# Ten selected features instead of eleven with an even split per tile, first-tile transposes moved into the table prelude, deeper id-row and output staging, and an early ScalarE warm-up

A Trainium2 kernel in raw Bass, reviewed for correctness before it was run.

## The reference

~~~python
import numpy as np
import jax
import jax.numpy as jnp
def _softmax(x, axis=-1):
    return jax.nn.softmax(x, axis=axis)
def _gelu(x):
    return jax.nn.gelu(x, approximate=True)
def _silu(x):
    return jax.nn.silu(x)
def _sigmoid(x):
    return jax.nn.sigmoid(x)
def _layernorm(x, axis=-1, eps=1e-05):
    m = jnp.mean(x, axis=axis, keepdims=True)
    v = jnp.var(x, axis=axis, keepdims=True)
    return (x - m) / jnp.sqrt(v + eps)
def _scatter_add(tgt, idx, src, axis=0):
    return tgt.at[idx].add(src)
def _segment_sum(src, seg, n):
    return jax.ops.segment_sum(src, seg, n)
kernel_name = 'mk_dlrm_tower_d1_rec_r8_cec4bd'
def setup_inputs(seed: int=0):
    np.random.seed(seed)
    _w = jnp.asarray
    def _rec_inputs():
        import jax
        import jax.numpy as jnp
        _tk = jax.random.key(seed)
        dense_ctx = jax.random.normal(jax.random.fold_in(_tk, 190), (2048, 16), jnp.float32)
        ids = jnp.stack([jax.random.randint(jax.random.fold_in(_tk, 200 + f), (2048,), 0, v, jnp.int32) for f, v in enumerate([1000, 12500, 1000, 1000, 1250, 12500, 125000, 1000, 1250, 12500, 1000, 1000, 1250, 1000, 12500, 12500, 1000, 1000, 12500, 1000, 1000, 1000, 1000, 1000, 1000, 12500, 12500, 12500, 1000, 1000, 1000, 1000])], axis=1)
        tbl_0 = 0.05 * jax.random.normal(jax.random.fold_in(_tk, 500 + 0), (1000, 128), jnp.float32)
        tbl_1 = 0.05 * jax.random.normal(jax.random.fold_in(_tk, 500 + 1), (12500, 128), jnp.float32)
        tbl_2 = 0.05 * jax.random.normal(jax.random.fold_in(_tk, 500 + 2), (1000, 128), jnp.float32)
        tbl_3 = 0.05 * jax.random.normal(jax.random.fold_in(_tk, 500 + 3), (1000, 128), jnp.float32)
        tbl_4 = 0.05 * jax.random.normal(jax.random.fold_in(_tk, 500 + 4), (1250, 128), jnp.float32)
        tbl_5 = 0.05 * jax.random.normal(jax.random.fold_in(_tk, 500 + 5), (12500, 128), jnp.float32)
        tbl_6 = 0.05 * jax.random.normal(jax.random.fold_in(_tk, 500 + 6), (125000, 128), jnp.float32)
        tbl_7 = 0.05 * jax.random.normal(jax.random.fold_in(_tk, 500 + 7), (1000, 128), jnp.float32)
        tbl_8 = 0.05 * jax.random.normal(jax.random.fold_in(_tk, 500 + 8), (1250, 128), jnp.float32)
        tbl_9 = 0.05 * jax.random.normal(jax.random.fold_in(_tk, 500 + 9), (12500, 128), jnp.float32)
        tbl_10 = 0.05 * jax.random.normal(jax.random.fold_in(_tk, 500 + 10), (1000, 128), jnp.float32)
        tbl_11 = 0.05 * jax.random.normal(jax.random.fold_in(_tk, 500 + 11), (1000, 128), jnp.float32)
        tbl_12 = 0.05 * jax.random.normal(jax.random.fold_in(_tk, 500 + 12), (1250, 128), jnp.float32)
        tbl_13 = 0.05 * jax.random.normal(jax.random.fold_in(_tk, 500 + 13), (1000, 128), jnp.float32)
        tbl_14 = 0.05 * jax.random.normal(jax.random.fold_in(_tk, 500 + 14), (12500, 128), jnp.float32)
        tbl_15 = 0.05 * jax.random.normal(jax.random.fold_in(_tk, 500 + 15), (12500, 128), jnp.float32)
        tbl_16 = 0.05 * jax.random.normal(jax.random.fold_in(_tk, 500 + 16), (1000, 128), jnp.float32)
        tbl_17 = 0.05 * jax.random.normal(jax.random.fold_in(_tk, 500 + 17), (1000, 128), jnp.float32)
        tbl_18 = 0.05 * jax.random.normal(jax.random.fold_in(_tk, 500 + 18), (12500, 128), jnp.float32)
        tbl_19 = 0.05 * jax.random.normal(jax.random.fold_in(_tk, 500 + 19), (1000, 128), jnp.float32)
        tbl_20 = 0.05 * jax.random.normal(jax.random.fold_in(_tk, 500 + 20), (1000, 128), jnp.float32)
        tbl_21 = 0.05 * jax.random.normal(jax.random.fold_in(_tk, 500 + 21), (1000, 128), jnp.float32)
        tbl_22 = 0.05 * jax.random.normal(jax.random.fold_in(_tk, 500 + 22), (1000, 128), jnp.float32)
        tbl_23 = 0.05 * jax.random.normal(jax.random.fold_in(_tk, 500 + 23), (1000, 128), jnp.float32)
        tbl_24 = 0.05 * jax.random.normal(jax.random.fold_in(_tk, 500 + 24), (1000, 128), jnp.float32)
        tbl_25 = 0.05 * jax.random.normal(jax.random.fold_in(_tk, 500 + 25), (12500, 128), jnp.float32)
        tbl_26 = 0.05 * jax.random.normal(jax.random.fold_in(_tk, 500 + 26), (12500, 128), jnp.float32)
        tbl_27 = 0.05 * jax.random.normal(jax.random.fold_in(_tk, 500 + 27), (12500, 128), jnp.float32)
        tbl_28 = 0.05 * jax.random.normal(jax.random.fold_in(_tk, 500 + 28), (1000, 128), jnp.float32)
        tbl_29 = 0.05 * jax.random.normal(jax.random.fold_in(_tk, 500 + 29), (1000, 128), jnp.float32)
        tbl_30 = 0.05 * jax.random.normal(jax.random.fold_in(_tk, 500 + 30), (1000, 128), jnp.float32)
        tbl_31 = 0.05 * jax.random.normal(jax.random.fold_in(_tk, 500 + 31), (1000, 128), jnp.float32)
        _rk = jax.random.fold_in(_tk, 7)
        W_top1 = 0.0441942 * jax.random.normal(jax.random.fold_in(_tk, 801), (512, 512), jnp.float32)
        W_top2 = 0.0441942 * jax.random.normal(jax.random.fold_in(_tk, 802), (512, 256), jnp.float32)
        W_top3 = 0.0625 * jax.random.normal(jax.random.fold_in(_tk, 803), (256, 1), jnp.float32)
        b_top1 = jnp.zeros((512,), jnp.float32)
        b_top2 = jnp.zeros((256,), jnp.float32)
        return (dense_ctx, ids, tbl_0, tbl_1, tbl_2, tbl_3, tbl_4, tbl_5, tbl_6, tbl_7, tbl_8, tbl_9, tbl_10, tbl_11, tbl_12, tbl_13, tbl_14, tbl_15, tbl_16, tbl_17, tbl_18, tbl_19, tbl_20, tbl_21, tbl_22, tbl_23, tbl_24, tbl_25, tbl_26, tbl_27, tbl_28, tbl_29, tbl_30, tbl_31, W_top1, b_top1, W_top2, b_top2, W_top3)
    dense_ctx, ids, tbl_0, tbl_1, tbl_2, tbl_3, tbl_4, tbl_5, tbl_6, tbl_7, tbl_8, tbl_9, tbl_10, tbl_11, tbl_12, tbl_13, tbl_14, tbl_15, tbl_16, tbl_17, tbl_18, tbl_19, tbl_20, tbl_21, tbl_22, tbl_23, tbl_24, tbl_25, tbl_26, tbl_27, tbl_28, tbl_29, tbl_30, tbl_31, W_top1, b_top1, W_top2, b_top2, W_top3 = _rec_inputs()
    def _L0_rec_setup():
        import jax, jax.numpy as jnp
        import numpy as np
        B, F, D = (2048, 32, 128)
        key = jax.random.key(seed)
        inputs = jax.random.normal(key, (B, F, D), dtype=jnp.float32)
        return {'inputs': inputs}
    _L0_rec_all = _L0_rec_setup()
    _L0_rec_in = {k: v for k, v in _L0_rec_all.items() if k in ()}
    del _L0_rec_all
    return {'dense_ctx': dense_ctx, 'ids': ids, 'tbl_0': tbl_0, 'tbl_1': tbl_1, 'tbl_2': tbl_2, 'tbl_3': tbl_3, 'tbl_4': tbl_4, 'tbl_5': tbl_5, 'tbl_6': tbl_6, 'tbl_7': tbl_7, 'tbl_8': tbl_8, 'tbl_9': tbl_9, 'tbl_10': tbl_10, 'tbl_11': tbl_11, 'tbl_12': tbl_12, 'tbl_13': tbl_13, 'tbl_14': tbl_14, 'tbl_15': tbl_15, 'tbl_16': tbl_16, 'tbl_17': tbl_17, 'tbl_18': tbl_18, 'tbl_19': tbl_19, 'tbl_20': tbl_20, 'tbl_21': tbl_21, 'tbl_22': tbl_22, 'tbl_23': tbl_23, 'tbl_24': tbl_24, 'tbl_25': tbl_25, 'tbl_26': tbl_26, 'tbl_27': tbl_27, 'tbl_28': tbl_28, 'tbl_29': tbl_29, 'tbl_30': tbl_30, 'tbl_31': tbl_31, 'W_top1': W_top1, 'b_top1': b_top1, 'W_top2': W_top2, 'b_top2': b_top2, 'W_top3': W_top3}
def reference(dense_ctx, ids, tbl_0, tbl_1, tbl_2, tbl_3, tbl_4, tbl_5, tbl_6, tbl_7, tbl_8, tbl_9, tbl_10, tbl_11, tbl_12, tbl_13, tbl_14, tbl_15, tbl_16, tbl_17, tbl_18, tbl_19, tbl_20, tbl_21, tbl_22, tbl_23, tbl_24, tbl_25, tbl_26, tbl_27, tbl_28, tbl_29, tbl_30, tbl_31, W_top1, b_top1, W_top2, b_top2, W_top3):
    import jax
    import jax.numpy as jnp
    def _L0_rec_ref(inputs):
        import jax, jax.numpy as jnp
        import numpy as np
        B, F, D = (2048, 32, 128)
        dot_products = jnp.einsum('bfd,bgd->bfg', inputs, inputs)
        num_feas = inputs.shape[1]
        iu, ju = jnp.triu_indices(num_feas, k=1)
        return dot_products[:, iu, ju]
    e = jnp.stack([tbl_0[ids[:, 0]], tbl_1[ids[:, 1]], tbl_2[ids[:, 2]], tbl_3[ids[:, 3]], tbl_4[ids[:, 4]], tbl_5[ids[:, 5]], tbl_6[ids[:, 6]], tbl_7[ids[:, 7]], tbl_8[ids[:, 8]], tbl_9[ids[:, 9]], tbl_10[ids[:, 10]], tbl_11[ids[:, 11]], tbl_12[ids[:, 12]], tbl_13[ids[:, 13]], tbl_14[ids[:, 14]], tbl_15[ids[:, 15]], tbl_16[ids[:, 16]], tbl_17[ids[:, 17]], tbl_18[ids[:, 18]], tbl_19[ids[:, 19]], tbl_20[ids[:, 20]], tbl_21[ids[:, 21]], tbl_22[ids[:, 22]], tbl_23[ids[:, 23]], tbl_24[ids[:, 24]], tbl_25[ids[:, 25]], tbl_26[ids[:, 26]], tbl_27[ids[:, 27]], tbl_28[ids[:, 28]], tbl_29[ids[:, 29]], tbl_30[ids[:, 30]], tbl_31[ids[:, 31]]], axis=1)
    z = _L0_rec_ref(e)
    z = z.reshape(z.shape[0], -1)
    h = jnp.concatenate([z, dense_ctx], axis=1)
    h = jnp.maximum(h @ W_top1 + b_top1, 0.0)
    h = jnp.maximum(h @ W_top2 + b_top2, 0.0)
    y = h @ W_top3
    return y
_drawn_inputs = setup_inputs
def setup_inputs(seed=0):
    import zlib
    import numpy as np
    out = dict(_drawn_inputs(seed))
    spreads = {'b_top1': (0.0, 0.1), 'b_top2': (0.0, 0.1)}
    factors = {}
    for name, (base, spread) in spreads.items():
        noise = np.random.default_rng([zlib.crc32(name.encode()), seed]).standard_normal(out[name].shape)
        drawn = base * np.exp(spread * noise) if base else spread * noise
        out[name] = jnp.asarray(drawn.astype(out[name].dtype))
    for name, factor in factors.items():
        out[name] = (out[name] * factor).astype(out[name].dtype)
    return out
~~~

## The kernel before

This version passed the check below.

~~~python
from contextlib import ExitStack
import concourse.bass as bass
from concourse import mybir
F32 = mybir.dt.float32
F32R = mybir.dt.float32r
I32 = mybir.dt.int32
ALU = mybir.AluOpType
ACT = mybir.ActivationFunctionType
P = 128
N_FEAT = 32
N_DENSE = 16
HALF = N_FEAT // 2
N_SEL = 11
SEL_ROWS = 1000
SEL_K = 8
SEL_P = SEL_ROWS // SEL_K
K_HALF = SEL_K // 2
N_GATH = N_FEAT - N_SEL
CHUNK = 4
CHUNKS = [(c, min(CHUNK, N_GATH - c)) for c in range(0, N_GATH, CHUNK)]
NC = len(CHUNKS)
PAIR_TILES = 2
SEL_IN_STEP = (N_SEL - N_SEL // 2, N_SEL // 2)
PAIR = PAIR_TILES * P
ROW_SLOTS = 2
RAW_SLOTS = 8
def feature_slots(shapes):
    small = [f for f in range(N_FEAT) if shapes[f][0] == SEL_ROWS]
    selected = small[:N_SEL]
    return selected, [f for f in range(N_FEAT) if f not in selected]
def weight_rows(slots):
    def pair(a, b):
        i, j = sorted((slots[a], slots[b]))
        return i * N_FEAT - i * (i + 1) // 2 + j - i - 1
    n_pairs = N_FEAT * (N_FEAT - 1) // 2
    rows = []
    for g in range(HALF):
        for f in range(N_FEAT):
            h = f - HALF
            if f < HALF:
                rows.append(pair(f, g + HALF))
            elif h < g:
                rows.append(pair(f, g + HALF))
            elif h > g:
                rows.append(pair(g, h))
            else:
                rows.append(n_pairs + g)
    return rows
def dlrm_tower(nc, dense, ids, ids_selected, tables_selected, tables_gathered,
               w1, b1, w2, b2, w3, identity, row_numbers, upper_mask, out):
    n_samples = ids.shape[0]
    n_tiles = n_samples // P
    n_loops = (n_tiles - 2) // 4
    h1_n, h2_n = w2.shape
    K1, K2, K3 = w1.shape[0] // P, h1_n // P, h2_n // P
    assert n_tiles == 4 * n_loops + 4 and NC >= max(SEL_IN_STEP) and NC == 6
    with ExitStack() as ctx:
        def sb(name, shape, dt=F32):
            return ctx.enter_context(nc.sbuf_tensor(name, shape, dt))
        def psum(name, shape, dt=F32):
            return ctx.enter_context(nc.psum_tensor(name, shape, dt))
        def sem(name):
            return ctx.enter_context(nc.semaphore(name))
        rows_T = sb("rows_T", [P, 4, P, N_FEAT])
        table_hi = sb("table_hi", [P, N_SEL, SEL_K, P], F32R)
        table_lo = sb("table_lo", [P, N_SEL, SEL_K, P], F32R)
        gathered = sb("gathered", [P, 2, N_GATH, P])
        onehot = sb("onehot", [P, 2, K_HALF, PAIR], F32R)
        id_rows = sb("id_rows", [P, ROW_SLOTS, PAIR], I32)
        tile_ids = sb("tile_ids", [P, 4, N_GATH], I32)
        dense_sb = sb("dense_sb", [P, n_tiles, N_DENSE])
        ident = sb("ident", [P, P])
        row_no = sb("row_no", [P, SEL_K])
        mask = sb("mask", [P, HALF, HALF], I32)
        pairs = sb("pairs", [P, N_FEAT, N_FEAT])
        w1_sb = sb("w1_sb", [P, K1, h1_n])
        w2_sb = sb("w2_sb", [P, K2, h2_n])
        w3_sb = sb("w3_sb", [P, K3])
        b1_sb = sb("b1_sb", [P, K2])
        b2_sb = sb("b2_sb", [P, K3])
        x0 = sb("x0", [P, K1, P])
        x1 = sb("x1", [P, K2, P])
        x2 = sb("x2", [P, K3, P])
        y_sb = sb("y_sb", [1, P])
        raw_at = rows_T[:, 2:4, :, :].rearrange("p t s f -> p (t s f)")
        def raw(f):
            at = (f % RAW_SLOTS) * SEL_K * P
            return raw_at[0:SEL_P, at:at + SEL_K * P]
        rows_ps = psum("rows_ps", [P, 2, CHUNK, P])
        sel_ps = psum("sel_ps", [P, 2, 2, PAIR])
        gram_ps = psum("gram_ps", [P, P // 4, N_FEAT])
        x01_ps = psum("x01_ps", [P, K1, P])
        x2_ps = psum("x2_ps", [P, 4, P])
        row_no_in = sem("row_no_in")
        consts_in = sem("consts_in")
        weights_in = sem("weights_in")
        table_in = [sem(f"table_in{f}") for f in range(N_SEL)]
        id_row_in = [sem(f"id_row_in{s}") for s in range(ROW_SLOTS)]
        tile_ids_in = [sem(f"tile_ids_in{s}") for s in range(4)]
        chunk_in = [[sem(f"chunk_in{b}_{c}") for c in range(NC)] for b in range(2)]
        hi_ready = sem("hi_ready")
        table_ready = sem("table_ready")
        onehot_ready = sem("onehot_ready")
        onehot_used = sem("onehot_used")
        sel_moved = sem("sel_moved")
        chunk_turned = sem("chunk_turned")
        chunk_moved = sem("chunk_moved")
        gram_done = sem("gram_done")
        gram_read = sem("gram_read")
        pairs_merged = sem("pairs_merged")
        pairs_ready = sem("pairs_ready")
        x0_done = sem("x0_done")
        x0_ready = sem("x0_ready")
        x1_done = sem("x1_done")
        x1_ready = sem("x1_ready")
        x2_done = sem("x2_done")
        x2_ready = sem("x2_ready")
        y_done = sem("y_done")
        y_ready = sem("y_ready")
        out_stored = sem("out_stored")
        def count(i, a, per_tile=1, more=0):
            return i * (4 * per_tile) + (per_tile * a + more)
        def selection(i, a, e):
            return i, 2 * N_SEL, N_SEL * (1 + a // 2) + (SEL_IN_STEP[0] if a % 2 else 0) + e
        def wait_count(engine, semaphore, value):
            if not isinstance(value, int) or value > 0:
                engine.wait_ge(semaphore, value)
        block = ctx.enter_context(nc.Block())
        @block.sync
        def _(sp):
            def load_id_row(i, q_step, q):
                slot, f, pair = q % ROW_SLOTS, q % N_SEL, q // N_SEL
                if q >= ROW_SLOTS:
                    sp.wait_ge(onehot_ready, i * (2 * q_step) + 2 * (q - ROW_SLOTS + 1))
                column = i * (q_step // N_SEL * PAIR) + pair * PAIR
                sp.dma_start(id_rows[:, slot, :],
                             ids_selected[f:f + 1, bass.ds(column, PAIR)].to_broadcast([P, PAIR])
                             ).then_inc(id_row_in[slot], 16)
            sp.dma_start(row_no[:, :], row_numbers).then_inc(row_no_in, 16)
            sp.dma_start(raw(0), tables_selected[0]).then_inc(table_in[0], 16)
            load_id_row(0, 0, 0)
            load_id_row(0, 0, 1)
            sp.dma_start(raw(1), tables_selected[1]).then_inc(table_in[1], 16)
            sp.dma_start(ident[:, :], identity).then_inc(consts_in, 16)
            sp.dma_start(mask[:, :, :], upper_mask).then_inc(consts_in, 16)
            sp.dma_start(dense_sb[:, :, :], dense.rearrange("(t p) k -> p t k", p=P)).then_inc(consts_in, 16)
            for f in range(2, N_SEL):
                load_id_row(0, 0, f)
                if f >= RAW_SLOTS:
                    sp.wait_ge(table_ready, f - RAW_SLOTS + 1)
                sp.dma_start(raw(f), tables_selected[f]).then_inc(table_in[f], 16)
            for src, dst in ((w1.rearrange("(k p) n -> p k n", p=P), w1_sb[:, :, :]),
                             (w2.rearrange("(k p) n -> p k n", p=P), w2_sb[:, :, :]),
                             (w3, w3_sb[:, :]), (b1, b1_sb[:, :]), (b2, b2_sb[:, :])):
                sp.dma_start(dst, src).then_inc(weights_in, 16)
            def step(i, a):
                for e in range(SEL_IN_STEP[a % 2]):
                    load_id_row(*selection(i, a, e))
            step(0, 0)
            step(0, 1)
            with sp.Fori(0, n_loops) as i:
                for a in range(2, 6):
                    step(i, a)
            sp.wait_ge(out_stored, n_tiles * 16)
        @block.gpsimd
        def _(pool):
            def gather_tile(i, a):
                pool.wait_ge(tile_ids_in[a % 4], i * 16 + 16 * (a // 4 + 1))
                for c, (first, n) in enumerate(CHUNKS):
                    if not (isinstance(i, int) and 4 * i + a < 2):
                        pool.wait_ge(chunk_turned, count(i, a - 2, NC, c + 1))
                    pool.nop(nofuse=True)
                    for g in range(first, first + n):
                        slot_id = tile_ids[:, a % 4, g:g + 1]
                        nc.gpsimd.indirect_dma_start(
                            gathered[:, a % 2, g, :], None, tables_gathered[g],
                            bass.IndirectOffsetOnAxis(ap=slot_id, axis=0)).then_inc(chunk_in[a % 2][c], 16)
            gather_tile(0, 0)
            gather_tile(0, 1)
            with pool.Fori(0, n_loops) as i:
                for a in range(2, 6):
                    gather_tile(i, a)
            gather_tile(n_loops, 2)
            gather_tile(n_loops, 3)
        @block.tensor
        def _(pe):
            def turn_chunk(i, a, c):
                first, n = CHUNKS[c]
                pe.wait_ge(chunk_in[a % 2][c], (i * 2 + (a // 2 + 1)) * (16 * n))
                if not (isinstance(i, int) and NC * (4 * i + a) + c < 2):
                    pe.wait_ge(chunk_moved, count(i, a, NC, c - 1))
                for g in range(n):
                    last = nc.tensor.transpose(rows_ps[:, c % 2, g, :], gathered[:, a % 2, first + g, :],
                                               ident[:, :])
                last.then_inc(chunk_turned, 1)
            def select(i, q_step, q):
                f = q % N_SEL
                for h in range(2):
                    pe.wait_ge(onehot_ready, i * (2 * q_step) + 2 * q + h + 1)
                    if h == 0 and q >= 2:
                        pe.wait_ge(sel_moved, i * q_step + q - 1)
                    for kk in range(K_HALF):
                        k = h * K_HALF + kk
                        for part in (table_hi, table_lo):
                            last = nc.tensor.matmul(sel_ps[:, q % 2, 0, :], part[0:SEL_P, f, k, :],
                                                    onehot[0:SEL_P, h, kk, :],
                                                    start=(k == 0 and part is table_hi),
                                                    stop=(k == SEL_K - 1 and part is table_lo))
                    last.then_inc(onehot_used, 1)
            def gram(i, a):
                pe.wait_ge(chunk_moved, count(i, a, NC, NC))
                pe.wait_ge(sel_moved, (i * 2 + (a // 2 + 1)) * N_SEL)
                wait_count(pe, gram_read, count(i, a))
                for s in range(P // 4):
                    for j in range(4):
                        rows = rows_T[:, a % 4, j * (P // 4) + s, :]
                        last = nc.tensor.matmul(gram_ps[32 * j:32 * j + 32, s, :], rows, rows,
                                                start=True, stop=True)
                last.then_inc(gram_done, 1)
            def turn_pairs(i, a):
                pe.wait_ge(pairs_ready, count(i, a, 1, 1))
                wait_count(pe, x1_ready, count(i, a))
                for k in range(K1):
                    g = HALF + k * (P // N_FEAT)
                    last = nc.tensor.transpose(x01_ps[:, k, :],
                                               pairs[:, g:g + P // N_FEAT, :].rearrange("p g f -> p (g f)"),
                                               ident[:, :])
                last.then_inc(x0_done, 1)
            def layer1(i, a):
                pe.wait_ge(x0_ready, count(i, a, 1, 1))
                for n in range(K2):
                    for k in range(K1):
                        last = nc.tensor.matmul(x01_ps[:, n, :], w1_sb[:, k, n * P:(n + 1) * P], x0[:, k, :],
                                                start=(k == 0), stop=(k == K1 - 1))
                last.then_inc(x1_done, 1)
            def layer2(i, a):
                pe.wait_ge(x1_ready, count(i, a, 1, 1))
                wait_count(pe, y_ready, count(i, a))
                for n in range(K3):
                    for k in range(K2):
                        last = nc.tensor.matmul(x2_ps[:, n, :], w2_sb[:, k, n * P:(n + 1) * P], x1[:, k, :],
                                                start=(k == 0), stop=(k == K2 - 1))
                last.then_inc(x2_done, 1)
            def layer3(i, a):
                pe.wait_ge(x2_ready, count(i, a, 1, 1))
                for k in range(K3):
                    last = nc.tensor.matmul(x2_ps[0:1, K3, :], w3_sb[:, k:k + 1], x2[:, k, :],
                                            start=(k == 0), stop=(k == K3 - 1))
                last.then_inc(y_done, 1)
            def step(i, a, selections=True, turn=True, rest=True):
                parts = ([gram], [turn_pairs], [layer1], [layer2], [layer3], [])
                n_selections = SEL_IN_STEP[a % 2] if selections else 0
                for n in range(NC):
                    if turn:
                        turn_chunk(i, a, n)
                    if n < n_selections:
                        select(*selection(i, a, n))
                    if rest:
                        for part in parts[n]:
                            part(i, a - 1)
            for f in range(N_SEL):
                pe.wait_ge(table_ready, f + 1)
                select(0, 0, f)
            pe.wait_ge(consts_in, 48)
            step(0, 0, rest=False)
            pe.wait_ge(weights_in, 80)
            step(0, 1)
            with pe.Fori(0, n_loops) as i:
                for a in range(2, 6):
                    step(i, a)
            step(n_loops, 2, selections=False)
            step(n_loops, 3, selections=False)
            step(n_loops, 4, selections=False, turn=False)
        @block.scalar
        def _(act):
            def load_tile_ids(i, a):
                act.dma_start(tile_ids[:, a % 4, :], ids[bass.ds(count(i, a, P), P), :]
                              ).then_inc(tile_ids_in[a % 4], 16)
            def move_chunk(i, a, c):
                first, n = CHUNKS[c]
                act.wait_ge(chunk_turned, count(i, a, NC, c + 1))
                nc.scalar.activation(
                    rows_T[:, a % 4, :, N_SEL + first:N_SEL + first + n],
                    rows_ps[:, c % 2, 0:n, :].rearrange("p f s -> p s f"), ACT.Copy).then_inc(chunk_moved, 1)
            def move_selection(i, q_step, q, pair_place):
                act.wait_ge(onehot_used, i * (2 * q_step) + 2 * q + 2)
                nc.scalar.activation(
                    rows_T[:, 2 * pair_place:2 * pair_place + 2, :, q % N_SEL].rearrange("p t s -> p (t s)"),
                    sel_ps[:, q % 2, 0, :], ACT.Copy).then_inc(sel_moved, 1)
            def move_x0(i, a):
                act.wait_ge(x0_done, count(i, a, 1, 1))
                wait_count(act, x1_done, count(i, a))
                nc.scalar.activation(x0[:, :, :], x01_ps[:, :, :], ACT.Copy).then_inc(x0_ready, 1)
            def move_x1(i, a):
                act.wait_ge(x1_done, count(i, a, 1, 1))
                wait_count(act, x2_done, count(i, a))
                for n in range(K2):
                    last = nc.scalar.activation(x1[:, n, :], x01_ps[:, n, :], ACT.Relu, bias=b1_sb[:, n:n + 1])
                last.then_inc(x1_ready, 1)
            def move_x2(i, a):
                act.wait_ge(x2_done, count(i, a, 1, 1))
                wait_count(act, y_done, count(i, a))
                for n in range(K3):
                    last = nc.scalar.activation(x2[:, n, :], x2_ps[:, n, :], ACT.Relu, bias=b2_sb[:, n:n + 1])
                last.then_inc(x2_ready, 1)
            def move_y(i, a):
                act.wait_ge(y_done, count(i, a, 1, 1))
                wait_count(act, out_stored, count(i, a, 16))
                nc.scalar.activation(y_sb[:, :], x2_ps[0:1, K3, :], ACT.Copy).then_inc(y_ready, 1)
                act.wait_ge(y_ready, count(i, a, 1, 1))
                act.dma_start(out[:, bass.ds(count(i, a, P), P)], y_sb[:, :]
                              ).then_inc(out_stored, 16)
            def step(i, a, selections=True, turn=True, rest=True, ids_ahead=()):
                for ahead in ids_ahead:
                    load_tile_ids(i, ahead)
                parts = ([], [move_x0], [move_x1], [move_x2], [move_y], [])
                n_selections = SEL_IN_STEP[a % 2] if selections else 0
                for n in range(NC):
                    if turn:
                        move_chunk(i, a, n)
                    if n < n_selections:
                        if n == 0 and a % 2 == 0 and rest:
                            wait_count(act, gram_done, count(i, a))
                        move_selection(*selection(i, a, n), (a // 2 + 1) % 2)
                    if rest:
                        for part in parts[n]:
                            part(i, a - 1)
            for t in range(4):
                load_tile_ids(0, t)
            for f in range(N_SEL):
                act.wait_ge(table_in[f], 16)
                nc.scalar.activation(table_hi[0:SEL_P, f, :, :].rearrange("p k d -> p (k d)"), raw(f),
                                     ACT.Copy).then_inc(hi_ready, 1)
                if f >= 2:
                    move_selection(0, 0, f - 2, 0)
            move_selection(0, 0, N_SEL - 2, 0)
            move_selection(0, 0, N_SEL - 1, 0)
            step(0, 0, rest=False)
            act.wait_ge(weights_in, 80)
            step(0, 1)
            with act.Fori(0, n_loops) as i:
                for a, ids_ahead in ((2, (4, 5)), (3, (6,)), (4, (7,)), (5, ())):
                    step(i, a, ids_ahead=ids_ahead)
            step(n_loops, 2, selections=False)
            step(n_loops, 3, selections=False)
            step(n_loops, 4, selections=False, turn=False)
        @block.vector
        def _(dve):
            def compare(i, q_step, q):
                slot = q % ROW_SLOTS
                dve.wait_ge(id_row_in[slot], i * (q_step // ROW_SLOTS * 16) + 16 * (q // ROW_SLOTS + 1))
                for h in range(2):
                    if q >= 1:
                        dve.wait_ge(onehot_used, i * (2 * q_step) + 2 * q + h - 1)
                    for kk in range(K_HALF):
                        k = h * K_HALF + kk
                        last = nc.vector.tensor_scalar(onehot[:, h, kk, :], id_rows[:, slot, :],
                                                       row_no[:, k:k + 1], None, ALU.is_equal)
                    last.then_inc(onehot_ready, 1)
            def pack_pairs(i, a):
                dve.wait_ge(gram_done, count(i, a, 1, 1))
                wait_count(dve, x0_done, count(i, a))
                nc.vector.transpose(pairs[:, :, :], gram_ps[:, :, :].rearrange("p s g -> p g s")
                                    ).then_inc(gram_read, 1)
                dve.wait_ge(gram_read, count(i, a, 1, 1))
                dve.nop(nofuse=True)
                nc.vector.copy_predicated(pairs[:, HALF:, HALF:], mask[:, :, :], pairs[:, 0:HALF, 0:HALF]
                                          ).then_inc(pairs_merged, 1)
                dve.wait_ge(pairs_merged, count(i, a, 1, 1))
                diagonal = pairs[:, HALF:, :].rearrange("p g f -> p (g f)")[:, HALF::N_FEAT + 1]
                nc.vector.tensor_copy(diagonal, dense_sb[:, bass.ds(count(i, a), 1), :].rearrange(
                    "p t k -> p (t k)")).then_inc(pairs_ready, 1)
            def step(i, a, selections=True, rest=True):
                n_selections = SEL_IN_STEP[a % 2] if selections else 0
                for n in range(2):
                    if n < n_selections:
                        compare(*selection(i, a, n))
                if rest:
                    pack_pairs(i, a - 1)
                for n in range(2, n_selections):
                    compare(*selection(i, a, n))
            dve.wait_ge(row_no_in, 16)
            for f in range(N_SEL):
                dve.wait_ge(hi_ready, f + 1)
                nc.vector.tensor_tensor(table_lo[0:SEL_P, f, :, :].rearrange("p k d -> p (k d)"), raw(f),
                                        table_hi[0:SEL_P, f, :, :].rearrange("p k d -> p (k d)").bitcast(F32),
                                        ALU.subtract).then_inc(table_ready, 1)
                compare(0, 0, f)
            dve.wait_ge(consts_in, 48)
            step(0, 0, rest=False)
            step(0, 1)
            with dve.Fori(0, n_loops) as i:
                for a in range(2, 6):
                    step(i, a)
            step(n_loops, 2, selections=False)
            step(n_loops, 3, selections=False)
            step(n_loops, 4, selections=False)
def kernel(**inputs):
    import numpy as np
    import concourse.bacc as bacc
    from concourse.bass_utils import run_bass_kernel_spmd
    tables = [np.asarray(inputs[f"tbl_{f}"]) for f in range(N_FEAT)]
    selected, gathered = feature_slots([t.shape for t in tables])
    ids = np.asarray(inputs["ids"])
    arrays = {
        "dense": np.asarray(inputs["dense_ctx"]),
        "ids": ids[:, gathered],
        "ids_selected": ids[:, selected].T,
        "tables_selected": np.stack([tables[f].reshape(SEL_P, SEL_K * P) for f in selected]),
        **{f"table_{f}": tables[f] for f in gathered},
        "w1": np.asarray(inputs["W_top1"])[weight_rows(selected + gathered)],
        "b1": np.asarray(inputs["b_top1"]).reshape(-1, P).T,
        "w2": np.asarray(inputs["W_top2"]),
        "b2": np.asarray(inputs["b_top2"]).reshape(-1, P).T,
        "w3": np.asarray(inputs["W_top3"]).reshape(-1, P).T,
        "identity": np.eye(P, dtype=np.float32),
        "row_numbers": np.arange(P * SEL_K, dtype=np.float32).reshape(P, SEL_K),
        "upper_mask": np.tile(np.triu(np.ones((HALF, HALF), np.int32), 1), (P, 1, 1)),
    }
    arrays = {name: np.ascontiguousarray(a) for name, a in arrays.items()}
    nc = bacc.Bacc("TRN2", target_bir_lowering=False, num_devices=1)
    dram = {name: nc.dram_tensor(name, a.shape, mybir.dt.from_np(a.dtype), kind="ExternalInput").ap()
            for name, a in arrays.items()}
    n_samples = ids.shape[0]
    out = nc.dram_tensor("out", (1, n_samples), F32, kind="ExternalOutput").ap()
    dlrm_tower(nc, dram["dense"], dram["ids"], dram["ids_selected"], dram["tables_selected"],
               [dram[f"table_{f}"] for f in gathered], dram["w1"], dram["b1"], dram["w2"], dram["b2"],
               dram["w3"], dram["identity"], dram["row_numbers"], dram["upper_mask"], out)
    result = run_bass_kernel_spmd(nc, [arrays], core_ids=[0])
    return result.results[0]["out"].reshape(n_samples, 1)
~~~

## The change

The change evens out the steady state. Ten features come from one-hot selection and twenty-two from gathers, so every tile step carries five selections and the odd/even step sizes go away. The first tile's gathered rows are transposed and evacuated while the selected tables are still being split and used, so the prelude fills idle TensorE time. Id rows get four slots and the output row two, each with its own semaphore, and a one-element ScalarE copy runs early so that the activation-table load is paid during the first table loads.

~~~diff
--- before.py
+++ after.py
@@ -9,21 +9,21 @@
 P = 128
 N_FEAT = 32
 N_DENSE = 16
 HALF = N_FEAT // 2
-N_SEL = 11
+N_SEL = 10
 SEL_ROWS = 1000
 SEL_K = 8
 SEL_P = SEL_ROWS // SEL_K
 K_HALF = SEL_K // 2
 N_GATH = N_FEAT - N_SEL
 CHUNK = 4
 CHUNKS = [(c, min(CHUNK, N_GATH - c)) for c in range(0, N_GATH, CHUNK)]
 NC = len(CHUNKS)
-PAIR_TILES = 2
-SEL_IN_STEP = (N_SEL - N_SEL // 2, N_SEL // 2)
-PAIR = PAIR_TILES * P
-ROW_SLOTS = 2
+SEL_PER_TILE = N_SEL // 2
+FIRST_TURN = N_SEL - NC
+PAIR = 2 * P
+ROW_SLOTS = 4
 RAW_SLOTS = 8
 def feature_slots(shapes):
     small = [f for f in range(N_FEAT) if shapes[f][0] == SEL_ROWS]
     selected = small[:N_SEL]
@@ -52,9 +52,9 @@
     n_tiles = n_samples // P
     n_loops = (n_tiles - 2) // 4
     h1_n, h2_n = w2.shape
     K1, K2, K3 = w1.shape[0] // P, h1_n // P, h2_n // P
-    assert n_tiles == 4 * n_loops + 4 and NC >= max(SEL_IN_STEP) and NC == 6
+    assert n_tiles == 4 * n_loops + 4
     with ExitStack() as ctx:
         def sb(name, shape, dt=F32):
             return ctx.enter_context(nc.sbuf_tensor(name, shape, dt))
         def psum(name, shape, dt=F32):
@@ -80,9 +80,9 @@
         b2_sb = sb("b2_sb", [P, K3])
         x0 = sb("x0", [P, K1, P])
         x1 = sb("x1", [P, K2, P])
         x2 = sb("x2", [P, K3, P])
-        y_sb = sb("y_sb", [1, P])
+        y_sb = sb("y_sb", [1, 2, P])
         raw_at = rows_T[:, 2:4, :, :].rearrange("p t s f -> p (t s f)")
         def raw(f):
             at = (f % RAW_SLOTS) * SEL_K * P
             return raw_at[0:SEL_P, at:at + SEL_K * P]
@@ -91,8 +91,9 @@
         gram_ps = psum("gram_ps", [P, P // 4, N_FEAT])
         x01_ps = psum("x01_ps", [P, K1, P])
         x2_ps = psum("x2_ps", [P, 4, P])
         row_no_in = sem("row_no_in")
+        zero_set = sem("zero_set")
         consts_in = sem("consts_in")
         weights_in = sem("weights_in")
         table_in = [sem(f"table_in{f}") for f in range(N_SEL)]
         id_row_in = [sem(f"id_row_in{s}") for s in range(ROW_SLOTS)]
@@ -116,13 +117,13 @@
         x2_done = sem("x2_done")
         x2_ready = sem("x2_ready")
         y_done = sem("y_done")
         y_ready = sem("y_ready")
-        out_stored = sem("out_stored")
+        out_stored = [sem(f"out_stored{b}") for b in range(2)]
         def count(i, a, per_tile=1, more=0):
             return i * (4 * per_tile) + (per_tile * a + more)
         def selection(i, a, e):
-            return i, 2 * N_SEL, N_SEL * (1 + a // 2) + (SEL_IN_STEP[0] if a % 2 else 0) + e
+            return 4 * SEL_PER_TILE, N_SEL + SEL_PER_TILE * a + e
         def wait_count(engine, semaphore, value):
             if not isinstance(value, int) or value > 0:
                 engine.wait_ge(semaphore, value)
         block = ctx.enter_context(nc.Block())
@@ -153,16 +154,17 @@
                              (w2.rearrange("(k p) n -> p k n", p=P), w2_sb[:, :, :]),
                              (w3, w3_sb[:, :]), (b1, b1_sb[:, :]), (b2, b2_sb[:, :])):
                 sp.dma_start(dst, src).then_inc(weights_in, 16)
             def step(i, a):
-                for e in range(SEL_IN_STEP[a % 2]):
-                    load_id_row(*selection(i, a, e))
+                for e in range(SEL_PER_TILE):
+                    load_id_row(i, *selection(i, a, e))
             step(0, 0)
             step(0, 1)
             with sp.Fori(0, n_loops) as i:
                 for a in range(2, 6):
                     step(i, a)
-            sp.wait_ge(out_stored, n_tiles * 16)
+            for stored in out_stored:
+                sp.wait_ge(stored, n_tiles // 2 * 16)
         @block.gpsimd
         def _(pool):
             def gather_tile(i, a):
                 pool.wait_ge(tile_ids_in[a % 4], i * 16 + 16 * (a // 4 + 1))
@@ -246,32 +248,36 @@
                 for k in range(K3):
                     last = nc.tensor.matmul(x2_ps[0:1, K3, :], w3_sb[:, k:k + 1], x2[:, k, :],
                                             start=(k == 0), stop=(k == K3 - 1))
                 last.then_inc(y_done, 1)
-            def step(i, a, selections=True, turn=True, rest=True):
-                parts = ([gram], [turn_pairs], [layer1], [layer2], [layer3], [])
-                n_selections = SEL_IN_STEP[a % 2] if selections else 0
-                for n in range(NC):
+            def step(i, a, selections=SEL_PER_TILE, turn=True, rest=True):
+                parts = ([gram], [turn_pairs], [layer1], [layer2], [layer3])
+                for n in range(len(parts)):
                     if turn:
                         turn_chunk(i, a, n)
-                    if n < n_selections:
-                        select(*selection(i, a, n))
+                    if n < selections:
+                        select(i, *selection(i, a, n))
                     if rest:
                         for part in parts[n]:
                             part(i, a - 1)
+                for c in range(len(parts), NC):
+                    if turn:
+                        turn_chunk(i, a, c)
+            pe.wait_ge(consts_in, 48)
             for f in range(N_SEL):
                 pe.wait_ge(table_ready, f + 1)
                 select(0, 0, f)
-            pe.wait_ge(consts_in, 48)
-            step(0, 0, rest=False)
+                if f >= FIRST_TURN:
+                    turn_chunk(0, 0, f - FIRST_TURN)
+            step(0, 0, turn=False, rest=False)
             pe.wait_ge(weights_in, 80)
             step(0, 1)
             with pe.Fori(0, n_loops) as i:
                 for a in range(2, 6):
                     step(i, a)
-            step(n_loops, 2, selections=False)
-            step(n_loops, 3, selections=False)
-            step(n_loops, 4, selections=False, turn=False)
+            step(n_loops, 2, selections=0)
+            step(n_loops, 3, selections=0)
+            step(n_loops, 4, selections=0, turn=False)
         @block.scalar
         def _(act):
             def load_tile_ids(i, a):
                 act.dma_start(tile_ids[:, a % 4, :], ids[bass.ds(count(i, a, P), P), :]
@@ -304,47 +310,55 @@
                     last = nc.scalar.activation(x2[:, n, :], x2_ps[:, n, :], ACT.Relu, bias=b2_sb[:, n:n + 1])
                 last.then_inc(x2_ready, 1)
             def move_y(i, a):
                 act.wait_ge(y_done, count(i, a, 1, 1))
-                wait_count(act, out_stored, count(i, a, 16))
-                nc.scalar.activation(y_sb[:, :], x2_ps[0:1, K3, :], ACT.Copy).then_inc(y_ready, 1)
+                wait_count(act, out_stored[a % 2], i * 32 + a // 2 * 16)
+                nc.scalar.activation(y_sb[:, a % 2, :], x2_ps[0:1, K3, :], ACT.Copy).then_inc(y_ready, 1)
                 act.wait_ge(y_ready, count(i, a, 1, 1))
-                act.dma_start(out[:, bass.ds(count(i, a, P), P)], y_sb[:, :]
-                              ).then_inc(out_stored, 16)
-            def step(i, a, selections=True, turn=True, rest=True, ids_ahead=()):
+                act.dma_start(out[:, bass.ds(count(i, a, P), P)], y_sb[:, a % 2, :]
+                              ).then_inc(out_stored[a % 2], 16)
+            def step(i, a, selections=SEL_PER_TILE, turn=True, rest=True, ids_ahead=()):
                 for ahead in ids_ahead:
                     load_tile_ids(i, ahead)
-                parts = ([], [move_x0], [move_x1], [move_x2], [move_y], [])
-                n_selections = SEL_IN_STEP[a % 2] if selections else 0
-                for n in range(NC):
+                parts = ([], [move_x0], [move_x1], [move_x2], [move_y])
+                for n in range(len(parts)):
                     if turn:
                         move_chunk(i, a, n)
-                    if n < n_selections:
+                    if n < selections:
                         if n == 0 and a % 2 == 0 and rest:
                             wait_count(act, gram_done, count(i, a))
-                        move_selection(*selection(i, a, n), (a // 2 + 1) % 2)
+                        move_selection(i, *selection(i, a, n), (a // 2 + 1) % 2)
                     if rest:
                         for part in parts[n]:
                             part(i, a - 1)
+                for c in range(len(parts), NC):
+                    if turn:
+                        move_chunk(i, a, c)
+            def move_first(f):
+                move_selection(0, 0, f, 0)
+                if f >= FIRST_TURN:
+                    move_chunk(0, 0, f - FIRST_TURN)
             for t in range(4):
                 load_tile_ids(0, t)
+            act.wait_ge(zero_set, 1)
+            nc.scalar.activation(x2[0:1, 0, 1:2], x2[0:1, 0, 0:1], ACT.Copy)
             for f in range(N_SEL):
                 act.wait_ge(table_in[f], 16)
                 nc.scalar.activation(table_hi[0:SEL_P, f, :, :].rearrange("p k d -> p (k d)"), raw(f),
                                      ACT.Copy).then_inc(hi_ready, 1)
                 if f >= 2:
-                    move_selection(0, 0, f - 2, 0)
-            move_selection(0, 0, N_SEL - 2, 0)
-            move_selection(0, 0, N_SEL - 1, 0)
-            step(0, 0, rest=False)
+                    move_first(f - 2)
+            move_first(N_SEL - 2)
+            move_first(N_SEL - 1)
+            step(0, 0, turn=False, rest=False)
             act.wait_ge(weights_in, 80)
             step(0, 1)
             with act.Fori(0, n_loops) as i:
                 for a, ids_ahead in ((2, (4, 5)), (3, (6,)), (4, (7,)), (5, ())):
                     step(i, a, ids_ahead=ids_ahead)
-            step(n_loops, 2, selections=False)
-            step(n_loops, 3, selections=False)
-            step(n_loops, 4, selections=False, turn=False)
+            step(n_loops, 2, selections=0)
+            step(n_loops, 3, selections=0)
+            step(n_loops, 4, selections=0, turn=False)
         @block.vector
         def _(dve):
             def compare(i, q_step, q):
                 slot = q % ROW_SLOTS
@@ -369,17 +383,17 @@
                 dve.wait_ge(pairs_merged, count(i, a, 1, 1))
                 diagonal = pairs[:, HALF:, :].rearrange("p g f -> p (g f)")[:, HALF::N_FEAT + 1]
                 nc.vector.tensor_copy(diagonal, dense_sb[:, bass.ds(count(i, a), 1), :].rearrange(
                     "p t k -> p (t k)")).then_inc(pairs_ready, 1)
-            def step(i, a, selections=True, rest=True):
-                n_selections = SEL_IN_STEP[a % 2] if selections else 0
+            def step(i, a, selections=SEL_PER_TILE, rest=True):
                 for n in range(2):
-                    if n < n_selections:
-                        compare(*selection(i, a, n))
+                    if n < selections:
+                        compare(i, *selection(i, a, n))
                 if rest:
                     pack_pairs(i, a - 1)
-                for n in range(2, n_selections):
-                    compare(*selection(i, a, n))
+                for n in range(2, selections):
+                    compare(i, *selection(i, a, n))
+            nc.vector.memset(x2[0:1, 0, 0:1], 0.0).then_inc(zero_set, 1)
             dve.wait_ge(row_no_in, 16)
             for f in range(N_SEL):
                 dve.wait_ge(hi_ready, f + 1)
                 nc.vector.tensor_tensor(table_lo[0:SEL_P, f, :, :].rearrange("p k d -> p (k d)"), raw(f),
@@ -391,11 +405,11 @@
             step(0, 1)
             with dve.Fori(0, n_loops) as i:
                 for a in range(2, 6):
                     step(i, a)
-            step(n_loops, 2, selections=False)
-            step(n_loops, 3, selections=False)
-            step(n_loops, 4, selections=False)
+            step(n_loops, 2, selections=0)
+            step(n_loops, 3, selections=0)
+            step(n_loops, 4, selections=0)
 def kernel(**inputs):
     import numpy as np
     import concourse.bacc as bacc
     from concourse.bass_utils import run_bass_kernel_spmd
~~~

## The check

The check is the build for the chip, then a run in the instruction-level simulator with its race detector on. The run must end, and the outputs must be finite and agree with the reference within bounds. The ways it can end:

A. it passes
B. a data race: two accesses to the same memory (SBUF, PSUM or DRAM) that nothing orders, a PSUM bank conflict among them
C. a semaphore race: a wait that different increments can meet, or an increment or clear that is not ordered with a wait and can change what the wait sees
D. deadlock or hang: instructions wait on each other for ever, whether the build finds the cycle, the simulator stops, or the run times out
E. NaN or inf turns up in an output or on the way
F. wrong values: finite, but they differ from the reference by more than the check allows
G. a read of memory that was never written or still holds another tile's data, or an access out of bounds
H. the build refuses the kernel: no space, an operand or instruction that the hardware rules do not allow, or a check of the builder such as low-precision accumulation
I. the chip stops the program with an error

## The review, before the run

Geometry. `N_SEL = 10` gives `N_GATH = 22` and chunks of 4,4,4,4,4,2, so `NC = 6` and `FIRST_TURN = 4`. There are 16 tiles and `n_loops = 3`. `selection` returns step 20 and `q = 10 + 5a + e`. The total is 10 + 10 + 3·20 = 80 selections, which is 8 pairs × 10. The last id column is 2·512 + 3·256 = 1792, in bounds. 20 is divisible by 2, 4 and 10, so the `sel_ps` bank, id slot and feature stay fixed over loop trips. Every caller now passes `i` explicitly.

Id rows. A load for q waits for `onehot_ready` at 2(q−3), so compare q−4 has finished both halves. The compare waits for 80 per trip plus 16(q//4+1). For q=10 that is slot 2 at 48, after loads 2, 6 and 10. Each slot semaphore has one DMA in flight.

Prelude cycles. PE runs `select(f)`, then `turn_chunk(f-4)`. ACT runs hi(f), then `move_first(f-2)`.
- `turn_chunk(c)` needs `chunk_moved >= c-1`, so chunk c−2 must be moved. ACT does that in pass f = c+4, right after `move_selection(c+2)`.
- That pass needs only select(c+2) and turn(c−2), both issued by PE in its pass c+2.
- PE's select(c+4) needs hi(c+4) and `sel_moved` c+3. ACT supplies both without waiting for turn(c).
- At the tail, turn(5) needs chunk 3, which is moved in ACT pass 9. Chunks 4 and 5 are moved by the two trailing `move_first` calls.
- SP issues the identity DMA before its first wait, so `pe.wait_ge(consts_in, 48)` at the front closes no loop. Tile-id loads are issued before ACT waits for `zero_set`, so the gathers can start.

Aliasing. `raw` lies in `rows_T[:, 2:4]`. The early `move_chunk(0, 0, ·)` writes slot 0 and the prelude selections write slots 0 and 1, so they are disjoint. The first writes to slots 2 and 3 wait for `onehot_used` 22. PE reaches that only after `table_ready` 10, so DVE's last raw read is over.

Steady state. Every step has the order of the former odd step, with the sixth chunk last. `gram` waits for `chunk_moved` at 6 per tile and `sel_moved` at 10 per pair. ACT waits `gram_done >= 4i+a` before overwriting a pair. Next-tile chunk 0 waits for 6t−1, the previous user of that `rows_ps` bank. `sel_ps` keeps one bank per parity, guarded by `sel_moved >= q-1`.

Output. Tile t uses slot t%2 and must see t//2 stores of that parity: `i * 32 + a // 2 * 16`. In the loop a=1..4 this gives 32i, 32i+16, 32i+16, 32i+32. The tail gives 96, 112, 112. All match (4i+a)//2·16. The final waits are 128 each for eight stores per parity. Two stores can now overlap, but their `out` columns and `y_sb` halves are disjoint.

Warm-up. DVE's memset of `x2[0:1, 0, 0:1]` is ordered by `zero_set` before ACT reads it, so nothing unwritten is read. Later `move_x2` writes come after many ACT waits that depend on `hi_ready`. PE reads `x2` only after `x2_ready`.

Space. SBUF falls from about 212,400 to about 207,800 bytes per partition, against roughly 212,992 usable (the Trainium skill's SBUF page). PSUM stays at eight banks. There are 55 kernel semaphores.

Numerics. The high/low split is unchanged. `weight_rows(selected + gathered)` and the id columns follow the new slot order.

Least trust: `wait_count(act, out_stored[a % 2], i * 32 + a // 2 * 16)`. On the first trip with a=1 it becomes a register wait for 0, a value no earlier loop wait took. It is trivially met, and correct because slot 1 has no earlier store. The same place newly allows two dynamically addressed stores in flight. A detector that ignored the concrete offsets would object; one working on executed addresses would not.

A 0.90, B 0.03, C 0.02, D 0.02, E 0.005, F 0.01, G 0.005, H 0.005, I 0.005.

Forecast: A

## The result

The version passed the check.

## Why

The version passes because its new counts, waits and prelude order agree with each other. The run shows only the whole; the counts below come from the code, and every slip named is not run.

**Prelude order.** PE now runs `turn_chunk(0, 0, f - FIRST_TURN)` after each `select(0, 0, f)` from f = 4, and ACT answers in `move_first`. `turn_chunk` for chunk 2 sits in PE pass 6 and waits for one `chunk_moved`. ACT moves chunk 0 in its pass 6, through `move_first(4)`, which needs only select 4 and turn 0 from PE pass 4. The two passes of slack repeat up to chunk 5, which needs chunk 3, moved in ACT pass 9.

Suppose ACT had kept the tile-0 moves in `step(0, 0, ...)`. PE would stop in pass 6, after select 6 and before select 7. ACT would stop in pass 9 at `move_selection` 7, ahead of `step(0, 0, ...)`. PE would wait for `chunk_moved` and ACT for `onehot_used` at 16: a deadlock.

**Identity.** The early transposes read `ident`, so `pe.wait_ge(consts_in, 48)` moved ahead of the loop. SP issues those three loads before its first blocking wait, so no cycle arises. In its old place, the wait would come only after the early transposes.

**Id-row slots.** Each loop trip makes 20 selections, and 20 is a multiple of `ROW_SLOTS = 4`. Slot `q % ROW_SLOTS` therefore means the same slot on every trip, and `i * (q_step // ROW_SLOTS * 16)` adds 80 for five loads. The old 22 per trip would shift the slots by two each trip, and the integer division would lose increments. The feature index and the `sel_ps` bank stay fixed because 10 and 2 divide 20 as well.

**Output slots.** Store t uses `out_stored[a % 2]` and waits for 16·(t // 2), from `i * 32 + a // 2 * 16`. The three tail tiles 13, 14 and 15 wait for 96, 112 and 112, after six, seven and seven stores of their parity. The old `count(i, a, 16)` on the split semaphores would wait at tile 1 for 16 on a semaphore whose first store is issued only later by that same ACT code. One shared semaphore for both slots would let a later store's partial increments meet a wait meant for an earlier one; the Trainium skill's page "DMA: Bandwidth & Descriptors" describes that effect.

**Shared memory.** `raw` lies in `rows_T[:, 2:4]`. The early chunk moves write slot 0, and the prelude selections write slots 0 and 1. ACT's first write to slots 2 and 3 waits for `onehot_used` at 22. PE reaches that only after `table_ready` is 10, past the last raw read.

**Warm-up.** ACT's copy reads `x2[0:1, 0, 0:1]` after `zero_set`, which the memset increments. Without the memset it would read memory never written.

**Steady state.** Every step inside the loop has the order of the old odd step: five selections beside the first five chunks, and the sixth chunk last. The assertion on `NC` is gone, but 22 gathered features still make six chunks.

The evidence does not show which waits could be dropped, how much time is saved, or how close the values are to the bound. It also does not cover another `N_SEL` or tile count.

## On a chip

The pass does not show how closely a chip's float32r matmuls reproduce the selected rows from `table_hi` and `table_lo`, nor whether the early copy and earlier transposes save time there. On both points nothing is shown; no chip run appears above.

## The review in hindsight

The forecast was right. The deciding step was the prelude trace: "`turn_chunk(c)` needs `chunk_moved >= c-1`, so chunk c−2 must be moved. ACT does that in pass f = c+4". It set PE's new wait against the ACT pass that meets it, then checked the tail, chunks 3 to 5, where a two-pass lag could have run out. The output waits were also worked out tile by tile against the stores of one parity.

One path was left partly open. The prelude trace follows PE and ACT, while SP can also block there. Its load of id row f sits ahead of `raw(f)` and from f = 4 waits for compare f−4. That compare needs the table and id row of f−4, and for its second half select f−5, all fed by loads SP issued earlier. The four-slot look-ahead closes the path, but the review gave the id-row waits and slot counts without following SP's order through the table-load loop.

The place named as least trusted, the wait for 0 on the first trip, was sound: slot 1 has no earlier store.

## What to carry to other kernels

When a change moves work into a prelude, write each engine's passes side by side and check that every new wait is met by a pass that does not itself need the waiter's later work, to the very last item. When a ring gets more slots, check that the number of uses per loop trip is a multiple of the slot count, and recompute each per-trip term of the waits. Give each in-flight DMA slot its own semaphore, and recount the waits for that slot alone, since increments of two transfers on one semaphore can stand in for each other.
